# A change to a kernel

A Trainium2 kernel in raw Bass for eight cores. Each change is traced through the code before it is run; then its result is given, and at the end why.

## The inputs

From the reference program:

~~~python
kernel_name = 'mk_sandwich_d1_jaxref_1024_8283ee'
def setup_inputs(seed: int = 0):
    np.random.seed(seed)
    _w = jnp.asarray
    def _L0_attn_setup():
        import jax, jax.numpy as jnp
        import numpy as np
        D_MODEL = 1024
        N_HEADS = 16
        HEAD_DIM = 64
        WINDOW = 512
        ROPE_BASE = 10000.0
        def _rope_tables(L, hd, dtype):
            inv_freq = 1.0 / ROPE_BASE ** (jnp.arange(0, hd, 2, dtype=jnp.float32) / hd)
            freqs = jnp.arange(L, dtype=jnp.float32)[:, None] * inv_freq[None, :]
            cos = jnp.repeat(jnp.cos(freqs), 2, axis=-1).astype(dtype)
            sin = jnp.repeat(jnp.sin(freqs), 2, axis=-1).astype(dtype)
            return (cos, sin)
        def _rotate_half(x):
            x1 = x[..., ::2]
            x2 = x[..., 1::2]
            return jnp.stack((-x2, x1), axis=-1).reshape(x.shape)
        key = jax.random.key(seed)
        k1, k2, k3 = jax.random.split(key, 3)
        x = jax.random.normal(k1, (1, 4096, D_MODEL), jnp.float32)
        w_qkv = jax.random.normal(k2, (D_MODEL, 3 * D_MODEL), jnp.float32) * 0.02
        w_out = jax.random.normal(k3, (D_MODEL, D_MODEL), jnp.float32) * 0.02
        return {'x': x, 'w_qkv': w_qkv, 'w_out': w_out}
    _L0_attn_in = _L0_attn_setup()
    def _L0_ffn_setup():
        import jax, jax.numpy as jnp
        import numpy as np
        DIM = 1024
        def _reference_tuple_inner(x, W_r, W_k, W_v, mu_r, mu_k):
            B, T, C = x.shape
            x_prev = jnp.concatenate([jnp.zeros((B, 1, C), x.dtype), x[:, :-1, :]], axis=1)
            xr = mu_r * x + (1.0 - mu_r) * x_prev
            xk = mu_k * x + (1.0 - mu_k) * x_prev
            r = jax.nn.sigmoid(jnp.einsum('btc,dc->btd', xr, W_r))
            k = jnp.einsum('btc,dc->btd', xk, W_k)
            k_act = jnp.square(jax.nn.relu(k))
            out = r * jnp.einsum('btc,dc->btd', k_act, W_v)
            new_state = x[:, -1, :]
            return (out, new_state)
        key = jax.random.key(seed)
        ks = jax.random.split(key, 6)
        B, T, C = (8, 2048, DIM)
        x = jax.random.normal(ks[0], (B, T, C), dtype=jnp.float32)
        s = 1.0 / np.sqrt(C)
        W_r = jax.random.uniform(ks[1], (C, C), jnp.float32, -s, s)
        W_k = jax.random.uniform(ks[2], (C, C), jnp.float32, -s, s)
        W_v = jax.random.uniform(ks[3], (C, C), jnp.float32, -s, s)
        mu_r = jax.random.uniform(ks[4], (C,), jnp.float32)
        mu_k = jax.random.uniform(ks[5], (C,), jnp.float32)
        return {'x': x, 'W_r': W_r, 'W_k': W_k, 'W_v': W_v, 'mu_r': mu_r, 'mu_k': mu_k}
    _L0_ffn_in = _L0_ffn_setup()
    _d = {
        "L0_attn_x": _L0_attn_in["x"],
        "L0_attn_w_qkv": _L0_attn_in["w_qkv"],
        "L0_attn_w_out": _L0_attn_in["w_out"],
        "L0_ffn_W_r": _L0_ffn_in["W_r"],
        "L0_ffn_W_k": _L0_ffn_in["W_k"],
        "L0_ffn_W_v": _L0_ffn_in["W_v"],
        "L0_ffn_mu_r": _L0_ffn_in["mu_r"],
        "L0_ffn_mu_k": _L0_ffn_in["mu_k"],
    }
    _x0 = _d["L0_attn_x"]
    _d["L0_attn_x"] = jax.random.normal(jax.random.fold_in(jax.random.key(seed), 1), (4, 4096, 1024), dtype=_x0.dtype)
    del _x0
    return _d
~~~

## The kernel

This version passes the check below. Parts that the changes do not touch are left out, as marked.

~~~python
import numpy as np
import ml_dtypes
import concourse.bass as bass
import concourse.mybir as mybir
from concourse.bass_utils import run_bass_kernel_spmd
from contextlib import ExitStack
F32 = mybir.dt.float32
BF16 = mybir.dt.bfloat16
AF = mybir.ActivationFunctionType
ALU = mybir.AluOpType
AX = mybir.AxisListType
bfloat16 = ml_dtypes.bfloat16
D = 1024
NH = 16
HD = 64
EXT = 2560
NT = 20
QT0 = 3
NQ = NT - QT0
OUT_T = 2048
MASKV = -1e30
EPS = 1e-5
R = 8
RP = 6
SEMS = (
    "setup", "masks", "krows", "consts_on", "wk", "wv", "wq", "wo", "wff",
    "xA", "xB", "tabA", "tabB", "resA", "resB", "spA", "spB",
    "mv1", "rstd1", "xln", "mm", "emptyA", "emptyB", "nat",
    "sc", "mx", "nm", "rowE", "rowO", "st", "ex", "msk", "av", "oev",
    "mv2", "rstd2", "nb2", "t1n", "x2",
    "ld0", "ld1", "ld2", "ld3", "ld4", "ld5", "ld6", "ld7", "mv3", "rstd3", "xl2", "x2T", "mix", "mm2", "relu", "kact", "sg1", "sg2", "sig",
    "ff", "mv4", "rstd4", "nb4", "t2", "ob",
    "store0", "store1", "store2", "store3", "store4", "store5", "store6", "store7",
)
MM_SLOT = {"x": -2, "k0": 1, "k1": 3, "q0": 5, "kt": 6, "q1": 7, "m": 28, "v0": 9, "qt": 10, "v1": 11,
           "ot": 56, "w0": 57, "w1": 59}
STEP_SLOT = {"xload": -32, "tabload": -25, "stats1": -11, "rstd1": -10, "norm1": -7,
             "kodd": 7, "qodd": 11,
             "resload": 40, "stats2a": 58, "stats2b": 60, "rstd2": 61, "nb2": 62, "apply2": 63, "add2": 64, "spill": 65}
KV_SLOT = {"x": -2, "k0": 0, "k1": 1, "v0": 2, "v1": 3, "kt": 5, "kodd": 5,
           "xload": -24, "tabload": -23, "stats1": -6, "rstd1": -5, "norm1": -4}
ST_OFF = 31
AV_LAG = 3
N_FIRST = -30
N_LAST = 20 * (NT - 1) + 66
def slot_table():
    table = {}
    for t in range(NT):
        if t < QT0:
            for what, off in KV_SLOT.items():
                table[(what, 60 - 10 * (QT0 - t) + off)] = t
        else:
            for what, off in {**MM_SLOT, **STEP_SLOT}.items():
                table[(what, 20 * t + off)] = t
            for p in range(8):
                table[("s%d" % p, 20 * t + 12 + 2 * p)] = t
    return table
AT = slot_table()
def tile_at(n, what):
    return AT.get((what, n))
def mm_units():
    order = []
    for n in range(N_FIRST, N_LAST):
        for kind in MM_SLOT:
            t = tile_at(n, kind)
            if t is not None:
                order.append((kind, t))
    return {u: i for i, u in enumerate(order)}
MMI = mm_units()
def mm_no(kind, t):
    return MMI[(kind, t)] + 1
def pair_no(t, p):
    return (t - QT0) * 8 + p
def unit_at(n, lag):
    t, u = divmod(n - ST_OFF - lag, 20)
    g, kb = divmod(u, 5)
    if not QT0 <= t < NT or (t == QT0 and kb == 0):
        return None
    return t, g, kb
def unit_no(t, g, kb):
    if t == QT0:
        return g * 4 + kb - 1
    return 16 + (t - QT0 - 1) * 20 + g * 5 + kb
def mask_no(t, g, kb):
    if t == QT0:
        return g
    return 4 + (t - QT0 - 1) * 8 + g * 2 + (1 if kb == 4 else 0)
def group_no(t, g):
    return (t - QT0) * 4 + g
def rope_no(t, i):
    if t < QT0:
        return 2 * t + i
    return 6 + 4 * (t - QT0) + i
def build_nc():
    nc = bass.Bass("TRN2", target_bir_lowering=False)
    d_x = nc.dram_tensor("x_ext", [EXT, D], F32, kind="ExternalInput").ap()
    d_wqkv = nc.dram_tensor("wqkv", [D, 3 * D], F32, kind="ExternalInput").ap()
    d_wout = nc.dram_tensor("wout", [D, D], F32, kind="ExternalInput").ap()
    d_wr = nc.dram_tensor("wr", [D, D], F32, kind="ExternalInput").ap()
    d_wk = nc.dram_tensor("wk", [D, D], F32, kind="ExternalInput").ap()
    d_wv = nc.dram_tensor("wv", [D, D], F32, kind="ExternalInput").ap()
    d_tabs = nc.dram_tensor("tabs", [128, EXT], F32, kind="ExternalInput").ap()
    d_mus = nc.dram_tensor("mus", [128, 16], F32, kind="ExternalInput").ap()
    d_consts = nc.dram_tensor("consts", [128, 8], F32, kind="ExternalInput").ap()
    d_ident = nc.dram_tensor("ident", [128, 128], BF16, kind="ExternalInput").ap()
    d_mq = nc.dram_tensor("mq", [128, 5 * 640], BF16, kind="ExternalInput").ap()
    d_krows = nc.dram_tensor("krows", [64, 1024], BF16, kind="ExternalInput").ap()
    d_out = nc.dram_tensor("out", [OUT_T, D], F32, kind="ExternalOutput").ap()
    d_spill = nc.dram_tensor("x2spill", [NQ * 128, D], F32, kind="Internal").ap()
    es = ExitStack()
    S = {n: es.enter_context(nc.semaphore(n)) for n in SEMS}
# ... lines 112 to 118 left out
    with es:
        consts = es.enter_context(nc.sbuf_tensor("sb_consts", [128, 8], F32))
        mus = es.enter_context(nc.sbuf_tensor("sb_mus", [128, 16], F32))
        ident = es.enter_context(nc.sbuf_tensor("sb_ident", [128, 128], BF16))
        wbig = es.enter_context(nc.sbuf_tensor("wbig", [128, 24 * 1024], BF16))
        CE = consts[:, 2:3]
        CH = consts[:, 3:4]
        CHALO = consts[:, 5:6]
        def wslice(base, c, lo, n):
            return wbig[:, base * 8192 + c * 1024 + lo:base * 8192 + c * 1024 + lo + n]
        with ExitStack() as p1:
            def sb(name, shape, dt):
                return p1.enter_context(nc.sbuf_tensor(name, shape, dt))
# ... lines 132 to 139 left out
            xln = sb("xln", [128, 2048], BF16)
            xlt = sb("xlt", [128, 2048], BF16)
# ... lines 142 to 146 left out
            onat = sb("onat", [128, 1024], BF16)
            oTs = sb("oTs", [128, 1024], BF16)
# ... lines 149 to 158 left out
            PS = p1.enter_context(nc.psum_tensor("PS", [128, 4096], F32))
            PSf = PS.ap()
            PSb = PS.ap().bitcast(BF16)
            def mm_col(kind, t):
                return 3072 + (MMI[(kind, t)] % 2) * 512
            def empty_sem(kind, t):
                return S["emptyA"] if MMI[(kind, t)] % 2 == 0 else S["emptyB"]
            def empty_cnt(kind, t):
                return MMI[(kind, t)] // 2 + 1
            def wait_bank(pe, kind, t):
                i = MMI[(kind, t)]
                if i >= 2:
                    pe.wait_ge(S["emptyA"] if i % 2 == 0 else S["emptyB"], i // 2)
            def xsem(t):
                return S["xA"] if t % 2 == 0 else S["xB"]
            def tabsem(t):
                return S["tabA"] if t % 2 == 0 else S["tabB"]
            def ressem(t):
                return S["resA"] if t % 2 == 0 else S["resB"]
            def spsem(t):
                return S["spA"] if t % 2 == 0 else S["spB"]
            def odd_even_cnt(t, first):
                return 16 * ((t - first) // 2 + 1)
            def x_tile(t):
                return xb[:, (t % 2) * 1024:(t % 2) * 1024 + 1024]
            def x2_tile(t):
                return x2s[:, (t % 2) * 1024:(t % 2) * 1024 + 1024]
            def stat(tab, t, k, n):
                return tab[:, (t % 2) * 16 + k:(t % 2) * 16 + k + n]
# ... lines 188 to 200 left out
            def sync_p1(sync):
                for n in range(N_FIRST, N_LAST):
                    t = tile_at(n, "xload")
                    if t is not None:
                        if t >= 2:
                            sync.wait_ge(S["xln"], t - 1)
                        sync.dma_start(out=x_tile(t), in_=d_x[t * 128:(t + 1) * 128, :]).then_inc(xsem(t), 16)
                    if t == 0:
                        for dst, src in ((consts, d_consts), (mus, d_mus), (ident, d_ident)):
                            sync.dma_start(out=dst[:], in_=src).then_inc(S["setup"], 16)
                    if n == 30:
                        sync.wait_ge(S["wv"], 64)
                        sync.dma_start(out=bass.AP(kE, 64 * 8192, [[8192, 64], [1024, 8], [1, 1024]]),
                                       in_=bass.AP(d_krows.tensor, 0, [[1024, 64], [0, 8], [1, 1024]])).then_inc(S["krows"], 16)
                        sync.dma_start(out=bass.AP(kO, 0, [[8192, 64], [1024, 8], [1, 1024]]),
                                       in_=bass.AP(d_krows.tensor, 0, [[1024, 64], [0, 8], [1, 1024]])).then_inc(S["krows"], 16)
                        sync.dma_start(out=mqs[:], in_=d_mq).then_inc(S["masks"], 16)
                    t = tile_at(n, "tabload")
                    if t is not None:
                        if t >= 2:
                            done = "k1" if t - 2 < QT0 else "q1"
                            sync.wait_ge(empty_sem(done, t - 2), empty_cnt(done, t - 2))
                        sync.dma_start(out=tabs[:, (t % 2) * 128:(t % 2) * 128 + 128],
                                       in_=d_tabs[:, t * 128:(t + 1) * 128]).then_inc(tabsem(t), 16)
                    t = tile_at(n, "resload")
                    if t is not None:
                        if t >= QT0 + 2:
                            sync.wait_ge(spsem(t - 2), odd_even_cnt(t - 2, QT0))
                        sync.dma_start(out=x2_tile(t), in_=d_x[t * 128:(t + 1) * 128, :]).then_inc(ressem(t), 16)
                    t = tile_at(n, "m")
                    if t is not None:
                        par = (t % 2) * 1024
                        sync.wait_ge(empty_sem("m", t), empty_cnt("m", t))
                        sync.dma_start(out=bass.AP(qE, 64 * 2048 + par, [[2048, 1], [128, 8], [1, 128]]),
                                       in_=mT[64:72, :]).then_inc(S["rowE"], 16)
                        sync.dma_start(out=bass.AP(qO, par, [[2048, 1], [128, 8], [1, 128]]),
                                       in_=mT[0:8, :]).then_inc(S["rowO"], 16)
                    t = tile_at(n, "spill")
                    if t is not None:
                        sync.wait_ge(S["x2"], t - QT0 + 1)
                        sync.dma_start(out=d_spill[(t - 3) * 128:(t - 2) * 128, :], in_=x2_tile(t)).then_inc(spsem(t), 16)
            def transposes(pe, kind, t, src, base):
                col = 2 * mm_col(kind, t)
                for c in range(8):
                    last = pe.transpose(PSb[:, col + c * 128:col + (c + 1) * 128],
                                        src[:, base + c * 128:base + (c + 1) * 128], ident[:])
                last.then_inc(S["mm"], 1)
            def product(pe, kind, t, lhs, lbase, base, lo):
                col = mm_col(kind, t)
                for c in range(8):
                    last = pe.matmul(PSf[:, col:col + 512], lhs[:, lbase + c * 128:lbase + (c + 1) * 128],
                                     wslice(base, c, lo, 512), start=(c == 0), stop=(c == 7))
                last.then_inc(S["mm"], 1)
            def tensor_p1(pe):
                pe.wait_ge(S["setup"], 48)
                for n in range(N_FIRST, N_LAST):
                    for p in range(8):
                        t = tile_at(n, "s%d" % p)
                        if t is not None:
# ... lines 260 to 262 left out
                            if p == 0:
                                pe.wait_ge(empty_sem("kt", t), empty_cnt("kt", t))
                                pe.wait_ge(empty_sem("qt", t), empty_cnt("qt", t))
                            if pair_no(t, p) > 0:
                                pe.wait_ge(S["mx"], pair_no(t, p))
# ... lines 268 to 276 left out
                    if unit is not None:
                        t, g, kb = unit
                        no = unit_no(t, g, kb)
                        if g == 0 and kb == (1 if t == QT0 else 0):
                            pe.wait_ge(S["rowE"], 16 * (t - QT0 + 1))
                            pe.wait_ge(S["rowO"], 16 * (t - QT0 + 1))
                        if no >= 2:
                            pe.wait_ge(S["ex"], no - 1)
                        for i in range(4):
                            kk, qq = (kO, qO) if i % 2 else (kE, qE)
                            p = 2 * g + i // 2
                            kc = p * 1024 + ((t - 4 + kb) % R) * 128
                            qc = (t % 2) * 1024 + p * 128
                            last = pe.matmul(PSf[:, 1536 + (no % 2) * 512 + i * 128:1536 + (no % 2) * 512 + (i + 1) * 128],
                                             kk[:, kc:kc + 128], qq[:, qc:qc + 128], start=True, stop=True)
                        last.then_inc(S["st"], 1)
                    t = tile_at(n, "x")
                    if t is not None:
                        wait_bank(pe, "x", t)
                        pe.wait_ge(S["xln"], t + 1)
                        transposes(pe, "x", t, xln, (t % 2) * 1024)
                    t = tile_at(n, "k0")
                    if t is not None:
                        if t == 0:
                            pe.wait_ge(S["wk"], 64)
                        wait_bank(pe, "k0", t)
                        pe.wait_ge(empty_sem("x", t), empty_cnt("x", t))
                        product(pe, "k0", t, xlt, (t % 2) * 1024, 1, 0)
                    t = tile_at(n, "k1")
                    if t is not None:
                        wait_bank(pe, "k1", t)
                        product(pe, "k1", t, xlt, (t % 2) * 1024, 1, 512)
                    t = tile_at(n, "q0")
                    if t is not None:
                        if t == QT0:
                            pe.wait_ge(S["wq"], 64)
                        wait_bank(pe, "q0", t)
                        product(pe, "q0", t, xlt, (t % 2) * 1024, 0, 0)
                    t = tile_at(n, "kt")
                    if t is not None:
                        wait_bank(pe, "kt", t)
                        pe.wait_ge(S["nat"], rope_no(t, 1) + 1)
                        transposes(pe, "kt", t, knat, 0)
                    t = tile_at(n, "q1")
                    if t is not None:
                        wait_bank(pe, "q1", t)
                        product(pe, "q1", t, xlt, (t % 2) * 1024, 0, 512)
                    t = tile_at(n, "m")
                    if t is not None:
# ... lines 326 to 328 left out
                        pe.transpose(PSb[:, col:col + 128], nmb[:, (t % 2) * 128:(t % 2) * 128 + 128],
                                     ident[:]).then_inc(S["mm"], 1)
                    t = tile_at(n, "v0")
                    if t is not None:
                        if t == 0:
                            pe.wait_ge(S["wv"], 64)
                        wait_bank(pe, "v0", t)
                        product(pe, "v0", t, xlt, (t % 2) * 1024, 2, 0)
                    t = tile_at(n, "qt")
                    if t is not None:
                        wait_bank(pe, "qt", t)
                        pe.wait_ge(S["nat"], rope_no(t, 3) + 1)
                        transposes(pe, "qt", t, qnat, 0)
                    t = tile_at(n, "v1")
                    if t is not None:
                        wait_bank(pe, "v1", t)
                        product(pe, "v1", t, xlt, (t % 2) * 1024, 2, 512)
                    t = tile_at(n, "ot")
                    if t is not None:
                        wait_bank(pe, "ot", t)
                        pe.wait_ge(S["oev"], group_no(t, 3) + 1)
                        transposes(pe, "ot", t, onat, 0)
                    for h, kind in enumerate(("w0", "w1")):
                        t = tile_at(n, kind)
                        if t is not None:
                            if t == QT0:
                                pe.wait_ge(S["wo"], 64)
                            wait_bank(pe, kind, t)
                            pe.wait_ge(empty_sem("ot", t), empty_cnt("ot", t))
                            col = mm_col(kind, t)
                            for c in range(8):
                                last = pe.matmul(PSf[:, col:col + 512], oTs[:, c * 128:(c + 1) * 128],
                                                 wout_b[:, c * 1024 + h * 512:c * 1024 + h * 512 + 512],
                                                 start=(c == 0), stop=(c == 7))
                            last.then_inc(S["mm"], 1)
                    for lag in (AV_LAG + 1, AV_LAG):
                        unit = unit_at(n, lag)
                        if unit is None:
                            continue
                        t, g, kb = unit
                        no = unit_no(t, g, kb)
                        first = kb == (1 if t == QT0 else 0)
                        if first != (lag == AV_LAG + 1):
                            continue
# ... lines 373 to 376 left out
                        if first:
                            if g == 0:
                                pe.wait_ge(empty_sem("v1", t), empty_cnt("v1", t))
                            if group_no(t, g) > 0:
                                pe.wait_ge(S["oev"], group_no(t, g))
                        for i in range(4):
                            vc = ((t - 4 + kb) % R) * 1040 + (4 * g + i) * 65
# ... lines 384 to 388 left out
            def rope(ve, kind, t, i):
# ... lines 390 to 393 left out
                if no >= 2:
                    ve.wait_ge(S["nat"], no - 1)
                ve.wait_ge(S["mm"], mm_no(kind, t))
                ve.tensor_tensor(bass.AP(tmpA, toff, [[1024, 128], [64, 8], [32, 2], [1, 32]]),
                                 bass.AP(PS, base, [[4096, 128], [64, 8], [32, 2], [1, 32]]),
                                 bass.AP(tabs, tb, [[256, 128], [0, 8], [0, 2], [1, 32]]), ALU.mult)
                ve.tensor_tensor(bass.AP(tmpB, toff, [[1024, 128], [64, 8], [32, 2], [1, 32]]),
                                 bass.AP(PS, base + 32, [[4096, 128], [64, 8], [-32, 2], [1, 32]]),
                                 bass.AP(tabs, tb + 64, [[256, 128], [0, 8], [32, 2], [1, 32]]),
                                 ALU.mult).then_inc(empty_sem(kind, t), 1)
            def vector_p1(ve):
                ve.memset(nmf[:], 0.0)
# ... lines 406 to 410 left out
                for n in range(N_FIRST, N_LAST):
                    for p in range(8):
                        t = tile_at(n, "s%d" % p)
                        if t is not None:
# ... lines 415 to 428 left out
                            if p == 7:
                                par = (t % 2) * 128
                                ve.wait_ge(S["mx"], pair_no(t, p) + 1)
                                ve.tensor_tensor(nmb[:, par:par + 128], nmf[:], nmb[:, par:par + 128],
                                                 ALU.add).then_inc(S["nm"], 1)
                    unit = unit_at(n, AV_LAG + 1)
                    if unit is not None and unit[2] == 4:
                        t, g, kb = unit
                        ve.wait_ge(S["av"], unit_no(t, g, 4) + 1)
                        ve.reciprocal(rl[:], bass.AP(PS, 2560 + 64, [[4096, 128], [65, 4]]))
                        ve.drain()
                        if g == 0 and t > QT0:
                            ve.wait_ge(S["mm"], mm_no("ot", t - 1))
                        ve.tensor_tensor(bass.AP(onat, g * 256, [[1024, 128], [64, 4], [1, 64]]),
                                         bass.AP(PS, 2560, [[4096, 128], [65, 4], [1, 64]]),
                                         bass.AP(rl, 0, [[4, 128], [1, 4], [0, 64]]), ALU.mult).then_inc(S["oev"], 1)
                    for i, kind in ((0, "k0"), (1, "k1"), (2, "q0"), (3, "q1")):
                        t = tile_at(n, kind)
                        if t is not None:
                            if i == 0:
                                ve.wait_ge(tabsem(t), odd_even_cnt(t, 0))
                            rope(ve, kind, t, i)
                    t = tile_at(n, "m")
                    if t is not None:
                        col = 2 * mm_col("m", t)
                        ve.wait_ge(S["mm"], mm_no("m", t))
                        if t > QT0:
                            ve.wait_ge(S["rowE"], 16 * (t - QT0))
                            ve.wait_ge(S["rowO"], 16 * (t - QT0))
                        ve.tensor_copy(mT[:], PSb[:, col:col + 128]).then_inc(empty_sem("m", t), 1)
                    t = tile_at(n, "stats1")
                    if t is not None:
                        ve.wait_ge(xsem(t), odd_even_cnt(t, 0))
                        ve.bn_stats(stat(st1, t, 0, 6), x_tile(t)[:, 0:512])
                        ve.bn_stats(stat(st1, t, 6, 6), x_tile(t)[:, 512:1024])
                        ve.drain()
                        ve.bn_aggr(stat(st1, t, 12, 2), stat(st1, t, 0, 12)).then_inc(S["mv1"], 1)
                    t = tile_at(n, "norm1")
                    if t is not None:
                        ve.wait_ge(S["rstd1"], t + 1)
                        if t >= 2:
                            ve.wait_ge(S["mm"], mm_no("x", t - 2))
                        ve.tensor_scalar(xln[:, (t % 2) * 1024:(t % 2) * 1024 + 1024], x_tile(t), stat(st1, t, 12, 1),
                                         stat(st1, t, 14, 1), ALU.subtract, ALU.mult).then_inc(S["xln"], 1)
                    t = tile_at(n, "stats2a")
                    if t is not None:
                        ve.wait_ge(empty_sem("w0", t), empty_cnt("w0", t))
                        ve.bn_stats(stat(st2, t, 0, 6), t1[:, 0:512])
                    t = tile_at(n, "stats2b")
                    if t is not None:
                        ve.wait_ge(empty_sem("w1", t), empty_cnt("w1", t))
                        ve.bn_stats(stat(st2, t, 6, 6), t1[:, 512:1024])
                        ve.drain()
                        ve.bn_aggr(stat(st2, t, 12, 2), stat(st2, t, 0, 12)).then_inc(S["mv2"], 1)
                    t = tile_at(n, "nb2")
                    if t is not None:
                        ve.wait_ge(S["rstd2"], t - QT0 + 1)
                        ve.scalar_tensor_tensor(stat(st2, t, 15, 1), stat(st2, t, 12, 1), -1.0, stat(st2, t, 14, 1),
                                                ALU.mult, ALU.mult).then_inc(S["nb2"], 1)
            def rstd_of(sc, tab, t, done):
                sc.activation(stat(tab, t, 14, 1), stat(tab, t, 13, 1), AF.Ln, bias=CE, scale=1.0)
                sc.drain()
                sc.activation(stat(tab, t, 14, 1), stat(tab, t, 14, 1), AF.Exp, bias=0.0, scale=CH).then_inc(S[done], 1)
            def scalar_p1(sc):
                sc.wait_ge(S["setup"], 48)
                for n in range(N_FIRST, N_LAST):
                    unit = unit_at(n, 0)
                    if unit is not None:
                        t, g, kb = unit
                        no = unit_no(t, g, kb)
                        sc.wait_ge(S["st"], no + 1)
                        if no >= RP:
                            sc.wait_ge(S["av"], no - RP + 1)
                        halo = 4 <= t <= 7 and t - 4 + kb < 4
                        sc.activation(Pb[:, (no % RP) * 512:(no % RP) * 512 + 512],
                                      PSf[:, 1536 + (no % 2) * 512:2048 + (no % 2) * 512], AF.Exp,
                                      bias=CHALO if halo else 0.0, scale=0.125).then_inc(S["ex"], 1)
                    t = tile_at(n, "x")
                    if t is not None:
                        col = 2 * mm_col("x", t)
                        sc.wait_ge(S["mm"], mm_no("x", t))
                        sc.activation(xlt[:, (t % 2) * 1024:(t % 2) * 1024 + 1024], PSb[:, col:col + 1024],
                                      AF.Copy).then_inc(empty_sem("x", t), 1)
                    t = tile_at(n, "kt")
                    if t is not None:
                        col = 2 * mm_col("kt", t)
                        sc.wait_ge(S["mm"], mm_no("kt", t))
                        sc.activation(bass.AP(kE, (t % R) * 128, [[8192, 64], [1024, 8], [1, 128]]),
                                      PSb[0:64, col:col + 1024].rearrange("p (c f) -> p c f", c=8), AF.Copy)
                    t = tile_at(n, "kodd")
                    if t is not None:
                        col = 2 * mm_col("kt", t)
                        sc.wait_ge(S["mm"], mm_no("kt", t))
                        sc.activation(bass.AP(kO, 64 * 8192 + (t % R) * 128, [[8192, 64], [1024, 8], [1, 128]]),
                                      PSb[64:128, col:col + 1024].rearrange("p (c f) -> p c f", c=8),
                                      AF.Copy).then_inc(empty_sem("kt", t), 1)
                    for h, kind in enumerate(("v0", "v1")):
                        t = tile_at(n, kind)
                        if t is not None:
                            col = mm_col(kind, t)
                            sc.wait_ge(S["mm"], mm_no(kind, t))
                            sc.activation(bass.AP(v_aug, (t % R) * 1040 + h * 520, [[R * 1040, 128], [65, 8], [1, 64]]),
                                          PSf[:, col:col + 512].rearrange("p (h d) -> p h d", h=8),
                                          AF.Copy).then_inc(empty_sem(kind, t), 1)
                    t = tile_at(n, "qt")
                    if t is not None:
                        col = 2 * mm_col("qt", t)
                        par = (t % 2) * 1024
                        sc.wait_ge(S["mm"], mm_no("qt", t))
                        sc.activation(qE[0:64, par:par + 1024], PSb[0:64, col:col + 1024], AF.Copy)
                    t = tile_at(n, "qodd")
                    if t is not None:
                        col = 2 * mm_col("qt", t)
                        par = (t % 2) * 1024
                        sc.wait_ge(S["mm"], mm_no("qt", t))
                        sc.activation(qO[64:128, par:par + 1024], PSb[64:128, col:col + 1024],
                                      AF.Copy).then_inc(empty_sem("qt", t), 1)
                    t = tile_at(n, "ot")
                    if t is not None:
                        col = 2 * mm_col("ot", t)
                        sc.wait_ge(S["mm"], mm_no("ot", t))
                        sc.activation(oTs[:], PSb[:, col:col + 1024], AF.Copy).then_inc(empty_sem("ot", t), 1)
                    for h, kind in enumerate(("w0", "w1")):
                        t = tile_at(n, kind)
                        if t is not None:
                            col = mm_col(kind, t)
                            sc.wait_ge(S["mm"], mm_no(kind, t))
                            if t > QT0 and h == 0:
                                sc.wait_ge(S["x2"], t - QT0)
                            sc.activation(t1[:, h * 512:h * 512 + 512], PSf[:, col:col + 512],
                                          AF.Copy).then_inc(empty_sem(kind, t), 1)
                    t = tile_at(n, "rstd1")
                    if t is not None:
                        sc.wait_ge(S["mv1"], t + 1)
                        rstd_of(sc, st1, t, "rstd1")
                    t = tile_at(n, "rstd2")
                    if t is not None:
                        sc.wait_ge(S["mv2"], t - QT0 + 1)
                        rstd_of(sc, st2, t, "rstd2")
                    t = tile_at(n, "apply2")
                    if t is not None:
                        sc.wait_ge(S["nb2"], t - QT0 + 1)
                        sc.activation(t1[:], t1[:], AF.Identity, bias=stat(st2, t, 15, 1),
                                      scale=stat(st2, t, 14, 1)).then_inc(S["t1n"], 1)
            def weight_load(gp, dst, src, sem):
                for c in range(4):
                    gp.dma_start(out=dst[:, 2 * c:2 * c + 2, :], in_=src[:, 2 * c:2 * c + 2, :]).then_inc(S[sem], 16)
            def gpsimd_p1(gp):
# ... lines 577 to 583 left out
                for n in range(N_FIRST, N_LAST):
# ... lines 585 to 598 left out
                    for i, kind in ((0, "k0"), (1, "k1"), (2, "q0"), (3, "q1")):
                        t = tile_at(n, kind)
                        if t is not None:
                            no = rope_no(t, i)
                            toff = (no % 2) * 512
                            dst = knat if i < 2 else qnat
                            gp.wait_ge(empty_sem(kind, t), empty_cnt(kind, t))
                            if i == 0 and t > 0:
                                gp.wait_ge(S["mm"], mm_no("kt", t - 1))
                            if i == 2 and t > QT0:
                                gp.wait_ge(S["mm"], mm_no("qt", t - 1))
                            gp.tensor_tensor(dst[:, (i % 2) * 512:(i % 2) * 512 + 512], tmpA[:, toff:toff + 512],
                                             tmpB[:, toff:toff + 512], ALU.add).then_inc(S["nat"], 1)
                    t = tile_at(n, "add2")
                    if t is not None:
                        gp.wait_ge(S["t1n"], t - QT0 + 1)
                        gp.wait_ge(ressem(t), odd_even_cnt(t, QT0))
                        gp.tensor_tensor(x2_tile(t), x2_tile(t), t1[:], ALU.add).then_inc(S["x2"], 1)
                    t = tile_at(n, "v1")
                    if t == NT - 1:
                        gp.wait_ge(S["mm"], mm_no("v1", t))
                        for m, src in enumerate((d_wk, d_wr, d_wv)):
                            weight_load(gp, big[:, m], src.rearrange("(c p) f -> p c f", p=128), "wff")
# ... lines 622 to 627 left out
        with ExitStack() as p2:
            def sb(name, shape, dt):
                return p2.enter_context(nc.sbuf_tensor(name, shape, dt))
# ... lines 631 to 641 left out
            PS2 = p2.enter_context(nc.psum_tensor("PS2", [128, 4096], F32))
            PF = PS2.ap()
            PB2 = PS2.ap().bitcast(BF16)
            def ld_tile(i):
                return x2t[:, (i % 8) * 1024:(i % 8) * 1024 + 1024]
            def ld_sem(i):
                return S["ld%d" % (i % 8)]
            def store_sem(g):
                return S["store%d" % (g % 8)]
            def sp2sem(i):
                return S["spA"] if (i + 3) % 2 == 0 else S["spB"]
            def stat2(tab, i, k, n):
                return tab[:, (i % 2) * 16 + k:(i % 2) * 16 + k + n]
            def unit2(s, kind, i):
                return s * 24 + {"k": i, "r": 8 + i, "v": 16 + i}[kind]
            UNITS = ([("k", i) for i in range(8)] +
                     [("r", 0), ("r", 1), ("r", 2), ("r", 3), ("v", 0), ("v", 1), ("r", 4), ("r", 5),
                      ("v", 2), ("v", 3), ("r", 6), ("r", 7), ("v", 4), ("v", 5), ("v", 6), ("v", 7)])
            POS = {u: i for i, u in enumerate(UNITS)}
            def pos2(s, kind, i):
                return s * 24 + POS[(kind, i)]
            def bank2(s, kind, i):
                return (pos2(s, kind, i) % 6) * 512
            def owner(pos):
                s, i = divmod(pos, 24)
                kind, j = UNITS[i]
                return s, kind, j
            def sync_p2(sync):
                for i in range(17):
                    if i >= 8:
                        if i == 8:
                            sync.wait_ge(S["xl2"], 1)
                        else:
                            sync.wait_ge(store_sem(i - 9), 16 * ((i - 9) // 8 + 1))
                    sync.wait_ge(sp2sem(i), 16 * (i // 2 + 1))
                    sync.dma_start(out=ld_tile(i), in_=d_spill[i * 128:(i + 1) * 128, :]).then_inc(ld_sem(i), 16)
                    if i >= 8:
                        g = i - 8
                        sync.wait_ge(S["ob"], g + 1)
                        sync.dma_start(out=d_out[g * 128:(g + 1) * 128, :], in_=ld_tile(g + 1)).then_inc(
                            store_sem(g), 16)
                for g in range(9, 16):
                    sync.wait_ge(S["ob"], g + 1)
                    sync.dma_start(out=d_out[g * 128:(g + 1) * 128, :], in_=ld_tile(g + 1)).then_inc(store_sem(g), 16)
                for g in range(8):
                    sync.wait_ge(store_sem(g), 32)
            def turn_x2(pe, i):
                pe.wait_ge(S["xl2"], i + 1)
                if i >= 2:
                    pe.wait_ge(S["x2T"], i - 1)
                col = 2 * (3072 + (i % 2) * 512)
                for c in range(8):
                    last = pe.transpose(PB2[:, col + c * 128:col + (c + 1) * 128],
                                        xl2[:, (i % 2) * 1024 + c * 128:(i % 2) * 1024 + (c + 1) * 128], ident[:])
                last.then_inc(S["mm"], 1)
            def free_bank2(pe, pos):
                if pos >= 6:
                    s, kind, j = owner(pos - 6)
                    if kind == "k":
                        pe.wait_ge(S["kact"], s * 8 + j + 1)
                    if kind == "r":
                        pe.wait_ge(S["sg1"], s * 8 + j + 1)
                    if kind == "v":
                        pe.wait_ge(S["ff"], s * 8 + j + 1)
# ... lines 706 to 739 left out
            def ln3(ve, i):
                ve.wait_ge(ld_sem(i), 16 * (i // 8 + 1))
                ve.bn_stats(stat2(st3, i, 0, 6), ld_tile(i)[:, 0:512])
                ve.bn_stats(stat2(st3, i, 6, 6), ld_tile(i)[:, 512:1024])
                ve.drain()
                ve.bn_aggr(stat2(st3, i, 12, 2), stat2(st3, i, 0, 12)).then_inc(S["mv3"], 1)
            def norm3(ve, i):
                ve.wait_ge(S["rstd3"], i + 1)
                if i >= 2:
                    ve.wait_ge(S["mm"], mm_no("w1", NT - 1) + i - 1)
                ve.tensor_scalar(xl2[:, (i % 2) * 1024:(i % 2) * 1024 + 1024], ld_tile(i), stat2(st3, i, 12, 1),
                                 stat2(st3, i, 14, 1), ALU.subtract, ALU.mult).then_inc(S["xl2"], 1)
            def carry(ve, s):
                cur = (s % 2) * 4160
                prv = ((s - 1) % 2) * 4160
                ve.wait_ge(S["x2T"], 1 + 4 * s)
                ve.tensor_copy(bass.AP(x2T, cur + 7, [[8320, 128], [520, 8], [1, 1]]),
                               bass.AP(x2T, prv + 519, [[8320, 128], [520, 8], [1, 1]]))
            def mix_diff(ve, s):
                cur = (s % 2) * 4160
                ve.wait_ge(S["x2T"], 5 + 4 * s)
                ve.drain()
                ve.tensor_tensor(bass.AP(dbuf, 0, [[4096, 128], [512, 8], [1, 512]]),
                                 bass.AP(x2T, cur + 8, [[8320, 128], [520, 8], [1, 512]]),
                                 bass.AP(x2T, cur + 7, [[8320, 128], [520, 8], [1, 512]]), ALU.subtract)
                ve.drain()
            def mix_chunk(ve, s, c):
                cur = (s % 2) * 4160
                xo = (s % 2) * 4096
                xp = bass.AP(x2T, cur + c * 520 + 7, [[8320, 128], [1, 512]])
                if s >= 2 and c == 0:
                    ve.wait_ge(S["mm2"], pos2(s - 2, "r", 7) + 1)
                ve.scalar_tensor_tensor(xrT[:, xo + c * 512:xo + c * 512 + 512], dbuf[:, c * 512:(c + 1) * 512],
                                        mus[:, c:c + 1], xp, ALU.mult, ALU.add)
                last = ve.scalar_tensor_tensor(xkT[:, xo + c * 512:xo + c * 512 + 512], dbuf[:, c * 512:(c + 1) * 512],
                                               mus[:, 8 + c:9 + c], xp, ALU.mult, ALU.add)
                if c == 7:
                    last.then_inc(S["mix"], 1)
# ... lines 778 to 792 left out
            def nb4(ve, g):
                ve.wait_ge(S["rstd4"], g + 1)
                ve.scalar_tensor_tensor(stat2(st4, g, 15, 1), stat2(st4, g, 12, 1), -1.0, stat2(st4, g, 14, 1),
                                        ALU.mult, ALU.mult).then_inc(S["nb4"], 1)
            def vector_p2(ve):
# ... lines 798 to 806 left out
                for s in range(4):
# ... lines 808 to 822 left out
                    nb4(ve, 4 * s + 3)
            def rstd2(sc, tab, i, done):
                sc.activation(stat2(tab, i, 14, 1), stat2(tab, i, 13, 1), AF.Ln, bias=CE, scale=1.0)
                sc.drain()
                sc.activation(stat2(tab, i, 14, 1), stat2(tab, i, 14, 1), AF.Exp, bias=0.0, scale=CH).then_inc(S[done], 1)
            def x2T_out(sc, i):
                col = 2 * (3072 + (i % 2) * 512)
                sc.wait_ge(S["mm"], mm_no("w1", NT - 1) + i + 1)
                src = PB2[:, col:col + 1024].rearrange("p (c f) -> p c f", c=8)
                if i == 0:
                    sc.activation(bass.AP(x2T, 7, [[8320, 128], [520, 8], [1, 1]]), src[:, :, 127:128],
                                  AF.Copy).then_inc(S["x2T"], 1)
                else:
                    s, o = divmod(i - 1, 4)
                    if s >= 2:
                        sc.wait_ge(S["mix"], s - 1)
                    sc.activation(bass.AP(x2T, (s % 2) * 4160 + 8 + o * 128, [[8320, 128], [520, 8], [1, 128]]), src,
                                  AF.Copy).then_inc(S["x2T"], 1)
            def kact_out(sc, s, j):
                col = bank2(s, "k", j)
                sc.wait_ge(S["mm2"], pos2(s, "k", j) + 1)
                sc.activation(PF[:, col:col + 512], PF[:, col:col + 512], AF.Relu).then_inc(S["relu"], 1)
                sc.wait_ge(S["relu"], s * 8 + j + 1)
                if s > 0 and j == 0:
                    sc.wait_ge(S["mm2"], pos2(s - 1, "v", 7) + 1)
                sc.activation(kaT[:, j * 512:(j + 1) * 512], PF[:, col:col + 512], AF.Square).then_inc(S["kact"], 1)
            def sig_out(sc, s, j):
                no = s * 8 + j
                col = bank2(s, "r", j)
                r = rb[:, (no % 4) * 512:(no % 4) * 512 + 512]
                sc.wait_ge(S["mm2"], pos2(s, "r", j) + 1)
                if no >= 4:
                    sc.wait_ge(S["ff"], no - 3)
                sc.activation(r, PF[:, col:col + 512], AF.Exp, bias=0.0, scale=-1.0).then_inc(S["sg1"], 1)
                sc.wait_ge(S["sg1"], no + 1)
                sc.activation(r, r, AF.Ln, bias=1.0, scale=1.0).then_inc(S["sg2"], 1)
                sc.wait_ge(S["sg2"], no + 1)
                sc.activation(r, r, AF.Exp, bias=0.0, scale=-1.0).then_inc(S["sig"], 1)
            def t2_out(sc, g):
                fo = (g % 2) * 1024
                sc.wait_ge(S["mv4"], g + 1)
                rstd2(sc, st4, g, "rstd4")
                sc.wait_ge(S["nb4"], g + 1)
                sc.activation(ffb[:, fo:fo + 1024], ffb[:, fo:fo + 1024], AF.Identity, bias=stat2(st4, g, 15, 1),
                              scale=stat2(st4, g, 14, 1)).then_inc(S["t2"], 1)
# ... lines 868 to 891 left out
            def gpsimd_p2(gp):
                for g in range(16):
                    fo = (g % 2) * 1024
                    gp.wait_ge(S["t2"], g + 1)
                    gp.tensor_tensor(ld_tile(g + 1), ld_tile(g + 1), ffb[:, fo:fo + 1024], ALU.add).then_inc(S["ob"], 1)
# ... lines 897 to 930 left out
def _consts_for(half):
    consts = np.zeros((128, 8), np.float32)
    consts[:, 2] = EPS
    consts[:, 3] = -0.5
    consts[:, 5] = 0.0 if half else MASKV
    return consts
def _tabs_for(pos):
    p = np.maximum(pos, 0).astype(np.float64)
    inv_freq = 1.0 / 10000.0 ** (np.arange(0, HD, 2, dtype=np.float64) / HD)
    fr = p[:, None] * inv_freq[None, :]
    cos = np.cos(fr)
    sin = np.sin(fr)
    t = np.zeros((EXT, 128), np.float32)
    t[:, 0:32] = cos
    t[:, 32:64] = cos
    t[:, 64:96] = -sin
    t[:, 96:128] = sin
    return t
def _tabs_sbufmajor(t):
    out = np.zeros((128, EXT), np.float32)
    for j in range(NT):
        out[:, j * 128:(j + 1) * 128] = t[j * 128:(j + 1) * 128, :]
    return out
def _mq_for(half):
    ii = np.arange(128)
    first = np.where(ii[None, :] >= ii[:, None] + 1, 0.0, MASKV).astype(np.float32)
    diag = np.where(ii[None, :] <= ii[:, None], 0.0, MASKV).astype(np.float32)
    out = np.zeros((128, 5, 640), np.float32)
    out[:, :, 0:128] = first[:, None, :]
    out[:, :, 512:640] = diag[:, None, :]
    if half == 0:
        for q in range(4):
            out[:, q, 0:(4 - q) * 128] = MASKV
    return out.reshape(128, 5 * 640).astype(bfloat16)
# ... lines 965 to 1000 left out
~~~

## The check

Each version is built for the chip and then run in the instruction-level simulator with its race detector on. The run must end, and the outputs must be finite and agree with the reference within bounds. A version can fail by a data race, a semaphore race, a deadlock, NaN or inf, wrong values, a read of memory that it has not written, or a refusal by the build. The simulator fills memory that was never written with NaN and refuses most reads of bytes that still belong to an earlier tile.

## Change 1, to the kernel above

~~~diff
--- before.py
+++ after.py
@@ -24,7 +24,7 @@
 RP = 6
 SEMS = (
     "setup", "masks", "krows", "consts_on", "wk", "wv", "wq", "wo", "wff",
-    "xA", "xB", "tabA", "tabB", "resA", "resB", "spA", "spB",
+    "xA", "xB", "xtA", "xtB", "oT", "tabA", "tabB", "resA", "resB", "spA", "spB",
     "mv1", "rstd1", "xln", "mm", "emptyA", "emptyB", "nat",
     "sc", "mx", "nm", "rowE", "rowO", "st", "ex", "msk", "av", "oev",
     "mv2", "rstd2", "nb2", "t1n", "x2",
@@ -32,17 +32,17 @@
     "ff", "mv4", "rstd4", "nb4", "t2", "ob",
     "store0", "store1", "store2", "store3", "store4", "store5", "store6", "store7",
 )
-MM_SLOT = {"x": -2, "k0": 1, "k1": 3, "q0": 5, "kt": 6, "q1": 7, "m": 28, "v0": 9, "qt": 10, "v1": 11,
-           "ot": 56, "w0": 57, "w1": 59}
-STEP_SLOT = {"xload": -32, "tabload": -25, "stats1": -11, "rstd1": -10, "norm1": -7,
+MM_SLOT = {"k0": 1, "k1": 3, "q0": 5, "kt": 6, "q1": 7, "m": 28, "v0": 9, "qt": 10, "v1": 11,
+           "w0": 59, "w1": 61}
+STEP_SLOT = {"xload": -32, "xt": -5, "ot": 56, "tabload": -18, "stats1": -11, "rstd1": -10, "norm1": -7,
              "kodd": 7, "qodd": 11,
-             "resload": 40, "stats2a": 58, "stats2b": 60, "rstd2": 61, "nb2": 62, "apply2": 63, "add2": 64, "spill": 65}
-KV_SLOT = {"x": -2, "k0": 0, "k1": 1, "v0": 2, "v1": 3, "kt": 5, "kodd": 5,
-           "xload": -24, "tabload": -23, "stats1": -6, "rstd1": -5, "norm1": -4}
+             "resload": 40, "stats2a": 60, "stats2b": 62, "rstd2": 63, "nb2": 64, "apply2": 65, "add2": 66, "spill": 67}
+KV_SLOT = {"k0": 0, "k1": 1, "v0": 2, "v1": 3, "kt": 5, "kodd": 5,
+           "xload": -24, "tabload": -23, "stats1": -6, "rstd1": -5, "norm1": -4, "xt": -3}
 ST_OFF = 31
 AV_LAG = 3
 N_FIRST = -30
-N_LAST = 20 * (NT - 1) + 66
+N_LAST = 20 * (NT - 1) + 68
 def slot_table():
     table = {}
     for t in range(NT):
@@ -171,6 +171,8 @@
                     pe.wait_ge(S["emptyA"] if i % 2 == 0 else S["emptyB"], i // 2)
             def xsem(t):
                 return S["xA"] if t % 2 == 0 else S["xB"]
+            def xtsem(t):
+                return S["xtA"] if t % 2 == 0 else S["xtB"]
             def tabsem(t):
                 return S["tabA"] if t % 2 == 0 else S["tabB"]
             def ressem(t):
@@ -215,6 +217,21 @@
                         sync.dma_start(out=bass.AP(kO, 0, [[8192, 64], [1024, 8], [1, 1024]]),
                                        in_=bass.AP(d_krows.tensor, 0, [[1024, 64], [0, 8], [1, 1024]])).then_inc(S["krows"], 16)
                         sync.dma_start(out=mqs[:], in_=d_mq).then_inc(S["masks"], 16)
+                    t = tile_at(n, "xt")
+                    if t is not None:
+                        par = (t % 2) * 1024
+                        sync.wait_ge(S["xln"], t + 1)
+                        if t >= 2:
+                            sync.wait_ge(S["mm"], mm_no("v1", t - 2))
+                        sync.dma_start_transpose(out=bass.AP(xlt, par, [[2048, 128], [128, 8], [1, 128]]),
+                                                 in_=xln[:, par:par + 1024]).then_inc(xtsem(t), 16)
+                    t = tile_at(n, "ot")
+                    if t is not None:
+                        sync.wait_ge(S["oev"], group_no(t, 3) + 1)
+                        if t > QT0:
+                            sync.wait_ge(S["mm"], mm_no("w1", t - 1))
+                        sync.dma_start_transpose(out=bass.AP(oTs, 0, [[1024, 128], [128, 8], [1, 128]]),
+                                                 in_=onat[:]).then_inc(S["oT"], 16)
                     t = tile_at(n, "tabload")
                     if t is not None:
                         if t >= 2:
@@ -290,17 +307,12 @@
                             last = pe.matmul(PSf[:, 1536 + (no % 2) * 512 + i * 128:1536 + (no % 2) * 512 + (i + 1) * 128],
                                              kk[:, kc:kc + 128], qq[:, qc:qc + 128], start=True, stop=True)
                         last.then_inc(S["st"], 1)
-                    t = tile_at(n, "x")
-                    if t is not None:
-                        wait_bank(pe, "x", t)
-                        pe.wait_ge(S["xln"], t + 1)
-                        transposes(pe, "x", t, xln, (t % 2) * 1024)
                     t = tile_at(n, "k0")
                     if t is not None:
                         if t == 0:
                             pe.wait_ge(S["wk"], 64)
                         wait_bank(pe, "k0", t)
-                        pe.wait_ge(empty_sem("x", t), empty_cnt("x", t))
+                        pe.wait_ge(xtsem(t), odd_even_cnt(t, 0))
                         product(pe, "k0", t, xlt, (t % 2) * 1024, 1, 0)
                     t = tile_at(n, "k1")
                     if t is not None:
@@ -343,18 +355,13 @@
                     if t is not None:
                         wait_bank(pe, "v1", t)
                         product(pe, "v1", t, xlt, (t % 2) * 1024, 2, 512)
-                    t = tile_at(n, "ot")
-                    if t is not None:
-                        wait_bank(pe, "ot", t)
-                        pe.wait_ge(S["oev"], group_no(t, 3) + 1)
-                        transposes(pe, "ot", t, onat, 0)
                     for h, kind in enumerate(("w0", "w1")):
                         t = tile_at(n, kind)
                         if t is not None:
                             if t == QT0:
                                 pe.wait_ge(S["wo"], 64)
                             wait_bank(pe, kind, t)
-                            pe.wait_ge(empty_sem("ot", t), empty_cnt("ot", t))
+                            pe.wait_ge(S["oT"], 16 * (t - QT0 + 1))
                             col = mm_col(kind, t)
                             for c in range(8):
                                 last = pe.matmul(PSf[:, col:col + 512], oTs[:, c * 128:(c + 1) * 128],
@@ -438,7 +445,7 @@
                         ve.reciprocal(rl[:], bass.AP(PS, 2560 + 64, [[4096, 128], [65, 4]]))
                         ve.drain()
                         if g == 0 and t > QT0:
-                            ve.wait_ge(S["mm"], mm_no("ot", t - 1))
+                            ve.wait_ge(S["oT"], 16 * (t - QT0))
                         ve.tensor_tensor(bass.AP(onat, g * 256, [[1024, 128], [64, 4], [1, 64]]),
                                          bass.AP(PS, 2560, [[4096, 128], [65, 4], [1, 64]]),
                                          bass.AP(rl, 0, [[4, 128], [1, 4], [0, 64]]), ALU.mult).then_inc(S["oev"], 1)
@@ -467,7 +474,7 @@
                     if t is not None:
                         ve.wait_ge(S["rstd1"], t + 1)
                         if t >= 2:
-                            ve.wait_ge(S["mm"], mm_no("x", t - 2))
+                            ve.wait_ge(xtsem(t), odd_even_cnt(t - 2, 0))
                         ve.tensor_scalar(xln[:, (t % 2) * 1024:(t % 2) * 1024 + 1024], x_tile(t), stat(st1, t, 12, 1),
                                          stat(st1, t, 14, 1), ALU.subtract, ALU.mult).then_inc(S["xln"], 1)
                     t = tile_at(n, "stats2a")
@@ -503,12 +510,6 @@
                         sc.activation(Pb[:, (no % RP) * 512:(no % RP) * 512 + 512],
                                       PSf[:, 1536 + (no % 2) * 512:2048 + (no % 2) * 512], AF.Exp,
                                       bias=CHALO if halo else 0.0, scale=0.125).then_inc(S["ex"], 1)
-                    t = tile_at(n, "x")
-                    if t is not None:
-                        col = 2 * mm_col("x", t)
-                        sc.wait_ge(S["mm"], mm_no("x", t))
-                        sc.activation(xlt[:, (t % 2) * 1024:(t % 2) * 1024 + 1024], PSb[:, col:col + 1024],
-                                      AF.Copy).then_inc(empty_sem("x", t), 1)
                     t = tile_at(n, "kt")
                     if t is not None:
                         col = 2 * mm_col("kt", t)
@@ -543,11 +544,6 @@
                         sc.wait_ge(S["mm"], mm_no("qt", t))
                         sc.activation(qO[64:128, par:par + 1024], PSb[64:128, col:col + 1024],
                                       AF.Copy).then_inc(empty_sem("qt", t), 1)
-                    t = tile_at(n, "ot")
-                    if t is not None:
-                        col = 2 * mm_col("ot", t)
-                        sc.wait_ge(S["mm"], mm_no("ot", t))
-                        sc.activation(oTs[:], PSb[:, col:col + 1024], AF.Copy).then_inc(empty_sem("ot", t), 1)
                     for h, kind in enumerate(("w0", "w1")):
                         t = tile_at(n, kind)
                         if t is not None:
~~~

### Trace

1. The diff, in its order.
 - SEMS: adds `xtA`, `xtB`, `oT`.
 - MM_SLOT: drops `x` and `ot`; `w0` 57→59, `w1` 59→61.
 - STEP_SLOT and KV_SLOT: `xt` at -5 and -3, `ot` at 56, `tabload` -25→-18, and the stats2 chain and `spill` two later. N_LAST becomes +68.
 - `xtsem(t)`: by parity.
 - sync: two `dma_start_transpose`, xln→xlt and onat→oTs.
 - PE: the `x` and `ot` transposes go; `k0` waits `xtsem`, `w0`/`w1` wait `oT`.
 - vector: the onat write waits `oT`; `norm1` waits `xtsem(t-2)`.
 - scalar: the copies into xlt and oTs go.

2. Does MMI numbering still follow PE issue order? Slots mod 20 are k0 1, k1 3, q0 5, kt 6, q1 7, m 8, v0 9, qt 10, v1 11, w0 19, w1 1. The one new coincidence is `w1(t)` with `k0(t+3)`, at n = 20t+61. `mm_units` walks MM_SLOT, so k0 is numbered first; the PE body also issues `k0` before the `w0`/`w1` loop. The orders agree.

3. Does every remaining unit release its bank? k0, k1, q0, q1: the second rope multiply. kt: `kodd`. qt: `qodd`. m: the mT copy. v0, v1, w0, w1: scalar copies. Unit i waits for i//2 releases of its parity, so each parity's releases form a chain and a count names one unit. Around the coincidence the order is w0 = i, k0 = i+1, w1 = i+2. `w1` needs only w0's release, which scalar gives at 20t+59. The banks close for the printed units; the lines before the `m` transpose are left out.

4. Can sync block at the start? Its early order is xload 0 (n=6), tabload 0 (7), xload 1 (16), tabload 1 (17), xload 2 (26), then at n=27 `xt` 0 and `tabload` 2, then xload 3 (28).
 - `xt(0)` waits `xln` ≥ 1. stats1 is at 24, rstd1 25, norm1 26, needing only x(0) and setup constants, so it passes.
 - `tabload(2)` waits for the release of `k1(0)`, a slot-31 unit. It needs xlt(0), and `xt` stands above `tabload` in the loop, so the transpose is already issued. tab(0) is loaded. It passes.
 - `xload(3)` waits `xln` ≥ 2, norm1(1) at n=36. Vector meets k0(0) and k1(0) first, both fed. Scalar meets v0, v1 and kt of tile 0 before rstd1(1); PE can issue all three once wv is in and nat reaches 2. It passes.

5. Next, n=30 waits `wv` 64, issued by gpsimd; the start of gpsimd_p1 is left out and unchanged. `xt(1)` is at 37 after norm1(1) at 36. `tabload(3)` is at 60-18 = 42 and waits for `k1(1)`, slot 41, which needs `xt(1)`, already issued. With the old -25 it would be at 35, ahead of `xt(1)`, and would block; the move closes that. `xt(2)` at 47 waits `xln` 3 and `v1(0)` from slot 33. `xload(4)` at 48 waits norm1(2) at 46, which itself waits xtA ≥ 16. `xt(3)` at 55 follows norm1(3) at 53.

6. Steady state, counted from 20t. tabload(t+2) at 22 waits q1(t) at 7. m DMA(t) at 28 waits the mT copy at 28; vector before that needs k0(t+1) at 21, fed by `xt(t+1)` at 15. `xt(t+2)` at 35 waits norm1(t+2) at 33 and v1(t) at 11. `ot(t-1)` at 36 waits oev of group 3 of t-1, at 20(t-1)+54 = 34, and w1(t-2) at 21. PE's w0(t-1) and vector's g=0 write are both at 39, after sync's 36. resload(t) at 40 waits spill(t-2), issued at 27. No cycle appears.

7. Is xlt overwritten while read? `xt(t)` waits `mm_no("v1", t - 2)`. v1 is the last xlt reader of a tile (slot 11, or KV slot 3). The Trainium skill's TensorE page says matmuls complete in program order, so q1 and v0 are done too. Writer to reader: `k0` waits `odd_even_cnt(t, 0)`, which is 16 for t=0 and 1, 32 for 2, 160 for 19. k1 through v1 follow on PE.

8. Is xln overwritten while the DMA reads it? `norm1(t)` waits xtsem at `odd_even_cnt(t - 2, 0)`: t=2 gives 16 on xtA, t=19 gives 16·(17//2+1) = 144 on xtB. That is full completion of xt(t-2). The same wait keeps two transposes off one semaphore: xt(t+2) cannot issue until norm1(t+2), which needed xt(t) whole. The partial-increment hazard on the DMA page is therefore absent.

9. onat and oTs. `ot(t)` waits group 3's oev, after groups 0 to 2 on vector, and w1(t-1), the last oTs reader. Vector's g=0 write for t waits oT ≥ 16·(t-3), the completion of ot(t-1). PE waits 16·(t-2). Only one `ot` is in flight. For t=3 there is no earlier reader or writer of these tiles in the printed lines.

10. Operand legality. Both sources are bf16 SBUF, 128 partitions by 1024; both destinations are SBUF. Offsets are 0 or 2048 bytes, 32-byte aligned; the issuer is SP, an HWDGE queue. The destination `[[2048, 128], [128, 8], [1, 128]]` has partition step one row (xlt is 2048 wide, oTs 1024), with later steps inside the row. The matmuls need xlt[p, c·128+f] = xln[f, c·128+p]. An ordinary 1024×128 transpose cut into blocks of 128 output rows gives that. The Trainium skill does not say how the builder folds a three-dimensional destination, so this remains a small risk.

11. Could transposes corrupt each other? The DMA page warns of two transposing streams. Both kinds here issue from SP, which is one stream, and no other transposing DMA is printed. Ordinary loads beside them are allowed.

12. The shifted tail. w0 59, stats2a 60, w1 61, stats2b 62, rstd2 63, nb2 64, apply2 65, add2 66, spill 67. The next w0 copy into t1 is at 79 and waits x2 of tile t. For t=19 spill is n = 447, and the range ends before 448, so it is issued.

13. Phase 2 counts from `mm_no("w1", NT - 1)`. Units are now 5·20 + 6·17 = 202; w1(19) at n=441 is last, index 201, count 202, and turn_x2 continues from it. The parity of the final bank changed. Vector waited for w0's and w1's releases in stats2 before any `xl2`, so turn 0 and turn 1 find their banks drained.

14. Weighing. No certain fault was found. The riskiest new access is the xln→xlt transpose beside vector and PE, closed by `sync.wait_ge(S["mm"], mm_no("v1", t - 2))` and norm1's wait on `xtsem(t)`. The sync queue's start order is closed by `xt` standing above `tabload`, and by the -18 slot. What remains is the folding of the destination and the left-out lines. The forecast is a pass.

Verdict before the run: it passes the check (chance of passing: 82 in 100).

### Result

The version passed the check. It also gave the right result on a Trainium2 chip.

## Why change 1 passed

A near version deadlocked:

~~~text
DeadlockException: Deadlock detected!
simulate(): machine quiescent with 5 timeline(s) still parked — deadlock:
  Core 0: PE waits for SP, SP waits for ACT, ACT waits for PE.
  Core 0: PE is stuck at I-429 (EventSemaphore, just before kernel.py:268): xtB (Sem112) is 0 and must be >= 16. SP I-92 (DmaTransposeAnt, kernel.py:226) would add 16, but comes 3 instructions after I-89, where SP is stuck; 9 more instructions would add to it.
  Core 0: SP is stuck at I-89 (EventSemaphore, just before kernel.py:240): emptyA (Sem124) is 3 and must be >= 4. ACT I-8041 (Activation, kernel.py:531) would add 1, but comes 3 instructions after I-8038, where ACT is stuck; 97 more instructions would add to it.
[cut]
~~~

From that version to this one:

~~~diff
--- before.py
+++ after.py
@@ -35,5 +35,5 @@
 MM_SLOT = {"k0": 1, "k1": 3, "q0": 5, "kt": 6, "q1": 7, "m": 28, "v0": 9, "qt": 10, "v1": 11,
            "w0": 59, "w1": 61}
-STEP_SLOT = {"xload": -32, "xt": -5, "ot": 56, "tabload": -25, "stats1": -11, "rstd1": -10, "norm1": -7,
+STEP_SLOT = {"xload": -32, "xt": -5, "ot": 56, "tabload": -18, "stats1": -11, "rstd1": -10, "norm1": -7,
              "kodd": 7, "qodd": 11,
              "resload": 40, "stats2a": 60, "stats2b": 62, "rstd2": 63, "nb2": 64, "apply2": 65, "add2": 66, "spill": 67}
~~~

Sync issues its DMAs in program order and stops at each unmet wait, so the place most easily broken was where a table load stands relative to the new `xt` transpose.

Tile 3's `tabload` waits for the release of `k1(1)`, because `done = "k1" if t - 2 < QT0`. With five early units per tile, `k1(1)` is unit 6, so the wait is emptyA at least 4. `k1(1)` follows `k0(1)` on PE, and `k0(1)` waits `xtsem(1)`, that is xtB at least 16. `xt(1)`, at n=37, is the first to raise it.

With `"tabload": -25` tile 3's load falls at n=35, ahead of `xt(1)`. The near version's message shows this: PE waits for xtB, SP is stuck on emptyA 3 of 4, and the `DmaTransposeAnt` comes 3 instructions after that wait. The message names an ACT increment of emptyA, likely `v1(1)`, unit 8. In the code the fourth increment is vector's, from the second rope multiply of `k1(1)`; both depend on PE.

With `"tabload": -18` the load falls at n=42, after `xt(1)`. In the steady state it waits at 20t+22 for `q1(t)` of 20t+7. The rule that decides comes from the code's order and waits, and the message agrees. Both the simulator and the chip run passed.

The trace in hindsight. Step 5 decided it: it put `tabload(3)` at 42 against `xt(1)` at 37, and said of the old value that it "would be at 35, ahead of `xt(1)`, and would block", which is the near version's deadlock. Steps 4 and 6 carried the same check through the start and the steady state. The result settles step 10's doubt about how the three-dimensional transpose destination is folded: the values are right in the simulator and on the chip. Step 3 left the lines before the `m` transpose open, and step 5 relied on the omitted start of gpsimd_p1 being unchanged; the pass shows no fault there.

To carry over. When a transpose moves from PE to the sync queue, place it against every wait already on that queue. For the first tiles, whose slots differ, check that no earlier wait needs a product that the new DMA feeds.
